# A change to a kernel

A Trainium2 kernel in raw Bass for eight cores. Each change is traced through the code before it is run; then its result is given, and at the end why.

## The inputs

The reference program's inputs, by name, type and shape, before any split over the cores:

~~~text
L0_attn_x: float32 [16, 1024, 256]
L0_attn_W_ret: float32 [256, 256]
L0_attn_b_ret: float32 [256]
L0_attn_ln1_scale: float32 [256]
L0_attn_ln1_bias: float32 [256]
L0_attn_W1: float32 [256, 1024]
L0_attn_b1: float32 [1024]
L0_attn_W2: float32 [1024, 256]
L0_attn_b2: float32 [256]
L0_attn_ln2_scale: float32 [256]
L0_attn_ln2_bias: float32 [256]
L0_ffn_W_fc: float32 [1024, 256]
L0_ffn_ln_w: float32 [1024]
L0_ffn_ln_b: float32 [1024]
L0_ffn_W_proj: float32 [256, 1024]
~~~

## The kernel

This version passes the check below. Parts that the changes do not touch are left out, as marked.

~~~python
from contextlib import ExitStack
import concourse.bass as bass
from concourse import mybir
F32 = mybir.dt.float32
F16 = mybir.dt.float16
U32 = mybir.dt.uint32
ALU = mybir.AluOpType
ACT = mybir.ActivationFunctionType
AX_X = mybir.AxisListType.X
P = 128
H = 256
F = 1024
KC = H // P
FC = F // P
TILES = 4
TOK = TILES * P
HALF = 512
NG = 4
LAG, LAG2 = 3, 3
EARLY, EARLY1 = 2, 1
SQ = 5
WARM_START, WARM_X0, WARM_PARTS, WARM_RET, WARM_SUMS, WARM_XHAT = 11, 9, 5, 7, 2, 2
NORM_SCALE = 2.0 ** 10
PART_SCALE = 2.0 ** 14
GATE_SCALE = 2.0 ** 6
EPS = 1e-5
# ... lines 27 to 30 left out
N_COLUMNS = _next
ROWS = ("s1", "bias1", "b2", "s2", "bias2")
S_RET, S_W1, S_W1_RAW, S_B1, S_BIAS1, S_W2, S_LNW, S_LNB = range(8)
S_GELU = S_W1_RAW
X0T_AT, GATES_AT, STAT1_AT, RET_AT, X2T_AT = 1, 3, 2, 5, 6
STATX_AT = 2
XHAT_AT = 2
X0T0_AT, GATES0_AT, STATX0_AT = 3, 4, 7
X1_FIRST_AT, STAT1_FIRST_AT, STATX1_AT, X2T_FIRST_AT = 1, 2, 7, 7
STAT1_LATE_AT = 5
BIAS_FIRST = 2
BELOW_AT = {1: (0, 0), 3: (0, 1), 5: (1, 0), 6: (1, 1)}
BY_VECTOR = 3
STATZ_FIRST_AT, STATZ_LAST_AT, STAT1_LAST_AT = 1, 0, 1
X2T_SECOND_AT = {1: 3, 2: 5}
CENTRE_AT, OUT_AT = 2, {2: (3, 4), 3: (3, 5)}
PARTS_AT = 5
def preln_retention_ffn_ternary_kernel(nc, x, W_ret, W1, W2, W_fcT, W_projT, columns, b_rows, out):
    B, S, _ = x.shape
    BLOCKS = B * S // TOK
    assert S == 2 * TOK and BLOCKS == 4
    LAST = BLOCKS - 1
    X1_BY_VECTOR = (0,)
    TAIL = range(1, BLOCKS)
    x_flat = x.rearrange("b s d -> (b s) d")
    out_flat = out.rearrange("b s d -> (b s) d")
    with ExitStack() as ctx:
        def sb(name, shape, dt=F32):
            return ctx.enter_context(nc.sbuf_tensor(name, shape, dt))
        def sem(name):
            return ctx.enter_context(nc.semaphore(name))
# ... lines 62 to 65 left out
        qproj = sb("qproj", [P, FC, H], F16)
        wret_raw, w1_raw = sb("wret_raw", [P, KC, H]), sb("w1_raw", [P, KC, F])
        wfc_raw, wproj_raw = sb("wfc_raw", [P, KC, F]), sb("wproj_raw", [P, FC, H])
        cols = sb("cols", [P, N_COLUMNS])
        bret_half, b1_full, gate_col = sb("bret_half", [P, KC]), sb("b1_full", [P, FC]), sb("gate_col", [P, FC])
        rows = sb("rows", [P, len(ROWS), H])
        cs_row, bp_row = sb("cs_row", [P, H]), sb("bp_row", [P, H])
        def column(name):
            return cols[:, slice(*COLUMNS[name])]
# ... lines 75 to 93 left out
        z = sb("z", [P, TILES, H])
        x1, x2 = sb("x1", [P, 2, TILES, H]), sb("x2", [P, TILES, H])
        y = sb("y", [P, 2, TILES, H])
        work = sb("work", [P, FC, TOK])
        square = sb("square", [P, SQ, TOK])
        x0T_hi, x0T_lo = sb("x0T_hi", [P, KC, TOK], F16), sb("x0T_lo", [P, KC, TOK], F16)
        xhT_hi, xhT_lo = sb("xhT_hi", [P, KC, TOK], F16), sb("xhT_lo", [P, KC, TOK], F16)
        x2T_hi, x2T_lo = sb("x2T_hi", [P, KC, TOK], F16), sb("x2T_lo", [P, KC, TOK], F16)
        ret = sb("ret", [P, 2, KC, TOK])
        g1T_hi, g1T_lo = sb("g1T_hi", [P, FC, TOK], F16), sb("g1T_lo", [P, FC, TOK], F16)
        g2T_hi, g2T_lo = sb("g2T_hi", [P, FC, TOK], F16), sb("g2T_lo", [P, FC, TOK], F16)
        scratch = [work[:, 4 * n:4 * n + 4].rearrange("p c n -> p (c n)") for n in range(2)]
        g_sum = [work[:, 2 * n:2 * n + 2] for n in range(2)]
        x1_of = [x1[:, 0], x1[:, 1], x1[:, 0], w1_raw[:, 0].rearrange("p (t n) -> p t n", n=H)]
        x2T_second = w1_raw[:, 1].bitcast(F16).rearrange("p (h c n) -> p h c n", h=2, n=TOK)
        x2T = [(x2T_hi[:], x2T_lo[:]), (x2T_second[:, 0], x2T_second[:, 1])]
        w2_raw = x1[:].rearrange("p s t n -> p (s t) n")
        w1_junk = y[:].rearrange("p s t n -> p s (t n)")
        w1_product = y[:].rearrange("p s t n -> p s (t n)")[:, 1]
        w2_junk = g2T_hi[:].rearrange("p c n -> p (c n)").bitcast(F32)
        VARIANCE = {"x": (NORM_SCALE ** -2, EPS * NORM_SCALE ** -2), "h": (NORM_SCALE ** -2, EPS),
                    "z": (1.0, EPS), "1": (NORM_SCALE ** -2, EPS * NORM_SCALE ** -2)}
        parts = wret_raw[:].rearrange("p c n -> p (c n)").bitcast(F16).rearrange("p (c m) -> p c m", m=P)
        part_rows = w1_raw[:, 0, 0:H]
        pick_cs, pick_bp = w1_raw[:, 0, H:H + P], w1_raw[:, 0, H + P:2 * H]
        LN = ("x", "h", "z", "1")
        bn = {n: sb(f"bn_{n}", [P, TILES, 6]) for n in LN}
# ... lines 121 to 126 left out
        acc = [ctx.enter_context(nc.psum_tensor(f"acc{j}", [P, 2, H], F32)) for j in range(2)]
        ring = [ctx.enter_context(nc.psum_tensor(f"ring{j}", [P, HALF], F32)) for j in range(NG)]
        front = [ctx.enter_context(nc.psum_tensor(f"front{j}", [P, HALF], F32)) for j in range(2)]
        def acc_of(b):
            if b == LAST - 1:
                return [bank[:].rearrange("p (t d) -> p t d", d=H) for bank in front]
            return [bank[:] for bank in acc]
        def transposed_to(last_x2=False):
            return [bank[:].rearrange("p t d -> p (t d)") for bank in acc] if last_x2 else [bank[:] for bank in front]
        def totals_of(b, n):
            return (acc[n][:, 0] if b == LAST - 1 else front[n])[:, 0:TILES]
        b1_sums, w2_sums, abs_sums_all = acc[1][:, 0, 0:FC], acc[1][:, 0, FC:FC + 3], acc[0][:, 0, 0:2]
        loaded = {n: sem(f"loaded_{n}") for n in ("W_ret", "W1", "W2", "W_fc", "W_proj", "cols", "rows")}
# ... lines 140 to 149 left out
        w1_product_done, w1_lo_rest = sem("w1_product_done"), sem("w1_lo_rest")
        rows_ready, abs_read, ternary_done = sem("rows_ready"), sem("abs_read"), sem("ternary_done")
        nthr_ready, signs_done = sem("nthr_ready"), sem("signs_done")
        below_done = [sem("below_done0"), sem("below_done1")]
# ... lines 154 to 177 left out
        g_totals, sq_totals, g_means, g_diff = (
            sem(n) for n in ("g_totals", "sq_totals", "g_means", "g_diff"))
        down2, centred, y_ready = sem("down2"), sem("centred"), sem("y_ready")
        x0_first = sem("x0_first")
        block = ctx.enter_context(nc.Block())
        def nth(b, per, n):
            return b * per + n
        def x0t_at(k):
            return X0T0_AT if k == 0 else X0T_AT
        def gates_at(k):
            return GATES0_AT if k == 0 else GATES_AT
        def stat1_at(k):
            return {1: STAT1_FIRST_AT, LAST: STAT1_LATE_AT}.get(k, STAT1_AT)
        def store_tiles(b):
            return 1 if b == LAST else 2
        def x2t_at(k):
            return X2T_FIRST_AT if k == 1 else X2T_AT
        def statx_at(k):
            return {0: STATX0_AT, 1: STATX1_AT}.get(k, STATX_AT)
        def early(k):
            return EARLY if k in (1, LAST) else 0
        def squares_added(b):
            return FC - 2 if b == LAST else FC - 1
        def square_home(b, c):
            return nth(b, FC - 1, c - 1) % SQ
        def runs(b):
            return 0 <= b < BLOCKS
        def loads_of(b):
            return 16 * (b // 2) if b % 2 == 0 else 16 * (b // 2 + 1)
        @block.sync
        def _(sp):
            def tokens(flat, b, first=0, tiles=TILES):
                return flat[b * TOK + first * P:b * TOK + (first + tiles) * P, :].rearrange("(t p) d -> p t d", p=P)
            def load(b):
                sp.dma_start(x_in[:, b % 2], tokens(x_flat, b)).then_inc(x_loaded[b % 2], 16)
            def weight(dst, src, name):
                sp.dma_start(dst, src.rearrange("(c p) d -> p c d", p=P)).then_inc(loaded[name], 16)
# ... lines 215 to 238 left out
        def _(pool):
# ... lines 240 to 248 left out
            def inverse_root(n, b):
                if n == "g":
                    pool.wait_ge(g_diff, nth(b, 1, 1))
                    pool.tensor_scalar(var_eps[n][:], mean_sq[:], EPS, EPS, ALU.add, ALU.max)\
                        .then_inc(eps_added[n], 1)
                else:
                    pool.wait_ge(st_ready[n], nth(b, 1, 1))
                    pool.tensor_scalar(var_eps[n][:], mv[n][:, :, 1], *VARIANCE[n], ALU.mult, ALU.add)
                    pool.tensor_scalar(neg_mean[n][:], mv[n][:, :, 0], -1.0, None, ALU.mult)\
                        .then_inc(eps_added[n], 1)
                pool.wait_ge(eps_added[n], nth(b, 1, 1))
                pool.tensor_tensor(rstd[n][:], var_eps[n][:], expo[:], ALU.pow).then_inc(rs_done[n], 1)
                pool.wait_ge(rs_done[n], nth(b, 1, 1))
            def normalise(dst, src, n, done, first=0):
                for t in range(first, TILES):
                    last = pool.tensor_scalar(dst[:, t], src[:, t], neg_mean[n][:, t:t + 1],
                                              rstd[n][:, t:t + 1], ALU.add, ALU.mult)
                last.then_inc(done, 1)
            def over_tiles(row):
                return row[:, None, :].to_broadcast([P, TILES, H])
            def w1_low(half):
                cut = slice(half * F // 2, (half + 1) * F // 2)
                pool.tensor_scalar(w1_product[:, cut], w1_raw[:, 1, cut], w1_inv[:, 1:2], None, ALU.mult)\
                    .then_inc(w1_product_done, 1)
                pool.wait_ge(w1_product_done, half + 1)
                pool.wait_ge(w1_hi_done, KC)
                pool.tensor_tensor(w1_lo[:, 1, cut], w1_product[:, cut], w1_hi[:, 1, cut], ALU.subtract)\
                    .then_inc(w1_lo_rest, 1)
            def gate_roots(b):
                inverse_root("g", b)
                pool.tensor_scalar(g_back[:], rstd["g"][:], gate_back[:, 0:1], None, ALU.mult)\
                    .then_inc(gback_ready, 1)
            def add_bias(b):
                pool.tensor_tensor(x_bias[:, b % 2], x_in[:, b % 2], over_tiles(bias2_row), ALU.add)\
                    .then_inc(xbias_ready, 1)
            def add_square(b, c):
                pool.wait_ge(squared, nth(b, FC, c + 1))
                if c > 1:
                    pool.wait_ge(sq_added, nth(b, FC - 1, c - 1))
                total = g_sum[b % 2][:, 1]
                pool.tensor_tensor(total, total, square[:, square_home(b, c)], ALU.add).then_inc(sq_added, 1)
            def first_bias(b):
                pool.wait_ge(st_ready["x"], nth(b, 1, 1))
                add_bias(b)
            def residual(b):
                pool.wait_ge(xhat_ready, nth(b, 1, 1))
                pool.tensor_tensor(h_res[:, b % 2], xhat[:], over_tiles(s1_row), ALU.mult).then_inc(hmul_done, 1)
                pool.wait_ge(hmul_done, nth(b, 1, 1))
                pool.tensor_tensor(h_res[:, b % 2], h_res[:, b % 2], over_tiles(hbias_row), ALU.add)\
                    .then_inc(hres_ready, 1)
            def x2_out(b):
                inverse_root("1", b)
                normalise(x2, x1_of[b], "1", x2_ready)
            def add_row(b):
                pool.wait_ge(x2_ready, nth(b, 1, 1))
                if b == 0:
                    pool.wait_ge(ternary_rows_ready, 2)
                pool.tensor_tensor(x1_of[b], x1_of[b], over_tiles(bp_row), ALU.add).then_inc(x1b_ready, 1)
            def pick_rows():
                pool.wait_ge(b1_ready, 1)
                pool.wait_ge(w1_lo_done, 1)
                for pick, base, step in ((pick_cs, P // 2 - 1, -1), (pick_bp, -P // 2, 1)):
                    pool.affine_select(out=pick, in_=ones[:], compare_op=ALU.is_ge, fill=0.0,
                                       base=base, pattern=[[0, P]], channel_multiplier=step).then_inc(picks_ready, 1)
            def z_normalised(k):
                inverse_root("z", k)
                normalise(x1_of[k], z, "z", zn_done)
            def z_multiplied(k):
                pool.wait_ge(zn_done, k)
                pool.tensor_tensor(x1_of[k], x1_of[k], over_tiles(s2_row), ALU.mult).then_inc(zmul_done, 1)
            def z_to_x1(k):
                pool.wait_ge(zmul_done, k)
                pool.tensor_tensor(x1_of[k], x1_of[k], x_bias[:, k % 2], ALU.add).then_inc(x1_ready, 1)
            def hidden_normalised(b):
                inverse_root("h", b)
                normalise(xhat, hs, "h", xhat_ready)
            def next_x(b):
                inverse_root("x", b)
                normalise(x0, x_in[:, b % 2], "x", x0_ready)
            def x1_out(k):
                z_normalised(k)
                z_multiplied(k)
                z_to_x1(k)
            def first_layers():
# ... lines 333 to 341 left out
                for c in range(1, FC):
                    add_square(0, c)
                x1_out(1)
                first_bias(2)
# ... lines 346 to 348 left out
                hidden_normalised(3)
                gate_roots(0)
                add_row(0)
                add_row(1)
                x1_out(2)
                residual(3)
                x2_out(2)
                add_row(2)
            def second_layers():
                add_square(1, 1)
                z_normalised(LAST)
                z_multiplied(LAST)
                for c in (2, 3):
                    add_square(1, c)
                z_to_x1(LAST)
                for c in range(4, FC):
                    add_square(1, c)
                gate_roots(1)
                x2_out(LAST)
                for c in range(1, FC):
                    add_square(2, c)
                    if c == 3:
                        add_row(LAST)
                for c in range(1, squares_added(LAST) + 1):
                    add_square(LAST, c)
                    if c == 1:
                        gate_roots(2)
                gate_roots(LAST)
            inverse_root("x", 0)
            normalise(x0, x_in[:, 0], "x", x0_ready, BY_VECTOR)
            pool.wait_ge(w1_scaled, 2)
            pool.wait_ge(sums_w1, KC)
            w1_low(0)
            inverse_root("h", 0)
            normalise(xhat, hs, "h", xhat_ready, BY_VECTOR)
            w1_low(1)
            inverse_root("x", 1)
            normalise(x0, x_in[:, 1], "x", x0_ready)
            pool.wait_ge(loaded["rows"], 16)
            add_bias(0)
            pool.wait_ge(rows_ready, 2)
            pool.wait_ge(xhat_first, 1)
            residual(0)
            first_layers()
            second_layers()
        @block.scalar
        def _(act):
            act.dma_start(cols[:], columns).then_inc(loaded["cols"], 16)
            act.wait_ge(constants, 2)
            act.activation(warm_act[:], ones[:, 0:1], ACT.Gelu_apprx_tanh)
            def high_parts(b, dst, transposed, done, banks=transposed_to()):
                for m in range(KC):
                    act.wait_ge(transposed, nth(b, KC, m + 1))
                    act.activation(dst[:, m], banks[m], ACT.Copy).then_inc(done, 1)
            def gates_tanh(b):
                for m in range(KC):
                    act.wait_ge(gates_ready, nth(b, KC, m + 1))
                    act.activation(front[m][:], front[m][:], ACT.Tanh, bias=bret_half[:, m:m + 1],
                                   scale=ret_scale[:, 0:1]).then_inc(tanh_ready, 1)
            def abs_sums(n):
                act.wait_ge(loaded[("W_fc", "W_proj")[n]], 16)
                act.activation(scratch[n], (wfc_raw, wproj_raw)[n][:].rearrange("p c d -> p (c d)"), ACT.Abs,
                               accum_out=abs_sum[:, n:n + 1]).then_inc(sums_abs, 1)
            def below(n, half):
                if (n, half) == (0, 0):
                    act.wait_ge(nthr_ready, 1)
                raw = (wfc_raw, wproj_raw)[n]
                chunks = raw.shape[1] // 2
                flat = raw[:, half * chunks:(half + 1) * chunks].rearrange("p c d -> p (c d)")
                dst = scratch[n][:, half * F:(half + 1) * F]
                act.activation(dst, flat, ACT.Sign, bias=nthr[:, n:n + 1], scale=-1.0).then_inc(signs_done, 1)
                act.wait_ge(signs_done, 2 * n + half + 1)
                act.activation(dst, dst, ACT.Relu).then_inc(below_done[n], 1)
            def w2_high(half):
                cut = slice(half * FC // 2, (half + 1) * FC // 2)
                act.activation(w2_hi[:, cut], w2_raw[:, cut], ACT.Copy, scale=part_inv[:, S_W2:S_W2 + 1])\
                    .then_inc(w2_hi_done, 1)
            def gelu_second(b, c):
                g = ring[c % NG]
                act.wait_ge(up2, nth(b, FC, c + 1))
                act.activation(g[:], g[:], ACT.Gelu, scale=1.0 / NORM_SCALE).then_inc(gelu2, 1)
# ... lines 430 to 439 left out
            def start_sum(b):
                if b >= 2:
                    act.wait_ge(g_totals, nth(b - 2, 1, 1))
                act.activation(g_sum[b % 2][:, 0], ring[0][:], ACT.Copy).then_inc(g_started, 1)
            def gelu_and_high(k, c):
                g = ring[c % NG]
                act.wait_ge(up1, nth(k, FC, c + 1))
                act.activation(g[:], g[:], ACT.Gelu_apprx_tanh, bias=b1_full[:, c:c + 1],
                               scale=w1_scale[:, 0:1]).then_inc(gelu1, 1)
                act.wait_ge(gelu1, nth(k, FC, c + 1))
                act.activation(g1T_hi[:, c], g[:], ACT.Copy, scale=part_inv[:, S_GELU:S_GELU + 1])\
                    .then_inc(g1_hi, 1)
            def step(k):
                for c in range(FC):
                    if runs(k):
                        gelu_and_high(k, c)
                    if k == 0 and c == 0:
                        w2_high(1)
                    if c == x0t_at(k) and runs(k + 1):
                        high_parts(k + 1, x0T_hi, x0_transposed, x0_hi)
                    if k == 0 and c in BELOW_AT:
                        below(*BELOW_AT[c])
                    if c == gates_at(k) and runs(k + 1):
                        gates_tanh(k + 1)
                    if c == x2t_at(k) and k in (1, 2):
                        high_parts(k - 1, x2T[(k - 1) % 2][0], x2_transposed, x2_hi)
                for c in range(FC):
                    if k == 1:
                        second(k - 1, c)
                    if c == (XHAT_AT if k == 1 else 0) and runs(k + 1):
                        high_parts(k + 1, xhT_hi, xh_transposed, xh_hi)
            def second(b, c):
                gelu_second(b, c)
                act.wait_ge(gelu2, nth(b, FC, c + 1))
                act.activation(g2T_hi[:, c], ring[c % NG][:], ACT.Copy, scale=gate_col[:, c:c + 1])\
                    .then_inc(g2_hi, 1)
                squares(b, c)
                if c == 0:
                    start_sum(b)
            def second_layers():
                for b in TAIL:
                    for c in range(FC):
                        second(b, c)
                        if c == X2T_SECOND_AT.get(b):
                            high_parts(b + 1, x2T[(b + 1) % 2][0], x2_transposed, x2_hi, transposed_to(b + 1 == LAST))
# ... lines 485 to 514 left out
        def _(dve):
            count = [0]
            def go(instruction):
                count[0] += 1
                instruction.then_inc(dve_setup, 1)
            def settle():
                dve.wait_ge(dve_setup, count[0])
            def link(instruction):
                go(instruction)
                settle()
            def small_columns():
                dve.wait_ge(loaded["cols"], 16)
                for n, name in enumerate(("b1", "bias1", "ln_w", "ln_b")):
                    go(dve.tensor_reduce(out=small[:, n:n + 1], in_=column(name), axis=AX_X, op=ALU.max,
                                         apply_absolute_value=True))
                go(dve.tensor_tensor(s1_sq[:], column("s1"), column("s1"), ALU.mult))
                link(dve.tensor_scalar(bret_half[:], column("b_ret"), 0.5, None, ALU.mult))
                go(dve.tensor_tensor(sq_sum[:, S_B1:S_BIAS1 + 1], small[:, 0:2], small[:, 0:2], ALU.mult))
                link(dve.tensor_tensor(sq_sum[:, S_LNW:S_LNB + 1], small[:, 2:4], small[:, 2:4], ALU.mult))
            def power_roots(n, squares):
                link(dve.tensor_scalar(sq_all[:, n], squares, 2.0 ** -120, 4.0, ALU.max, ALU.mult))
                link(dve.tensor_scalar(root[:, n].bitcast(U32), sq_all[:, n].bitcast(U32), 1, 0x7F800000,
                                       ALU.logical_shift_right, ALU.bitwise_and))
                link(dve.reciprocal(ipow2[:, n], root[:, n]))
            def powers(n, done, value):
                dve.tensor_scalar(part_inv[:, n], ipow2[:, n], PART_SCALE * 2.0 ** -64, None, ALU.mult)\
                    .then_inc(done, 1)
                link(dve.tensor_scalar(pow2[:, n], root[:, n], 2.0 ** 64, None, ALU.mult))
                dve.wait_ge(done, value)
            def retention_scale():
                dve.wait_ge(totals_ret, 1)
                power_roots(slice(S_RET, S_RET + 1), ring[0][:, 0:1])
                powers(slice(S_RET, S_RET + 1), ret_scaled, 1)
                dve.tensor_scalar(ret_scale[:], pow2[:, S_RET:S_RET + 1], 0.5 / (NORM_SCALE * PART_SCALE), None,
                                  ALU.mult).then_inc(ret_scaled, 1)
            def retention_low():
                dve.wait_ge(wret_hi_done, 1)
                dve.scalar_tensor_tensor(wret_lo[:], wret_raw[:], part_inv[:, S_RET:S_RET + 1], wret_hi[:],
                                         ALU.mult, ALU.subtract).then_inc(wret_lo_done, 1)
            def w1_squares():
                dve.wait_ge(sums_w1, KC)
                link(dve.tensor_tensor(w1s_sq[:], w1_sq[:], s1_sq[:], ALU.mult))
                for n, src in ((S_W1, w1s_sq), (S_W1_RAW, w1_sq)):
                    dve.tensor_reduce(out=sq_sum[:, n:n + 1], in_=src[:], axis=AX_X, op=ALU.add)\
                        .then_inc(squares_w1, 1)
            def w1_root():
                dve.wait_ge(totals_w1, 1)
                power_roots(slice(S_W1, S_W1 + 1), ring[2][:, 0:1])
            def w1_scales():
                powers(slice(S_W1, S_W1 + 1), w1_scaled, 1)
                dve.tensor_scalar(w1_inv[:], column("s1"), part_inv[:, S_W1:S_W1 + 1], None, ALU.mult)\
                    .then_inc(w1_scaled, 1)
                link(dve.tensor_scalar(w1_scale[:], pow2[:, S_W1:S_W1 + 1], 1.0 / (NORM_SCALE * PART_SCALE), None,
                                       ALU.mult))
            def w1_low():
                dve.wait_ge(w1_hi_done, 1)
                dve.scalar_tensor_tensor(w1_lo[:, 0], w1_raw[:, 0], w1_inv[:, 0:1], w1_hi[:, 0],
                                         ALU.mult, ALU.subtract).then_inc(w1_lo_done, 1)
            def hidden_sums():
                go(dve.tensor_copy(sq_all[:, S_W1_RAW:S_BIAS1 + 1], ring[2][:, 1:4]))
                go(dve.tensor_copy(w1s_total[:], ring[2][:, 0:1]))
# ... lines 576 to 587 left out
            def thresholds():
                dve.wait_ge(totals_abs, 1)
                dve.tensor_scalar(thr[:], abs_sums_all, 0.5 / (H * F), 0.5e-6, ALU.mult, ALU.add)\
                    .then_inc(abs_read, 1)
                dve.wait_ge(abs_read, 1)
                dve.tensor_scalar(nthr[:], thr[:], -1.0, None, ALU.mult).then_inc(nthr_ready, 1)
            def w2_scales():
                go(dve.tensor_scalar(gate_back[:], pow2[:, S_LNW:S_LNW + 1], 1.0 / GATE_SCALE, None, ALU.mult))
                go(dve.tensor_scalar(lnb_back[:], pow2[:, S_LNB:S_LNB + 1], 1.0 / GATE_SCALE, None, ALU.mult))
                go(dve.tensor_scalar(gate_col[:], column("ln_w"), ipow2[:, S_LNW:S_LNW + 1],
                                     GATE_SCALE * 2.0 ** -64, ALU.mult, ALU.mult))
                go(dve.tensor_scalar(lnb_scaled[:], column("ln_b"), ipow2[:, S_LNB:S_LNB + 1],
                                     GATE_SCALE * 2.0 ** -64, ALU.mult, ALU.mult))
                link(dve.tensor_scalar(w2_scale[:], pow2[:, S_W2:S_W2 + 1], pow2[:, S_GELU:S_GELU + 1],
                                       PART_SCALE ** -2, ALU.mult, ALU.mult))
            def w2_low(half):
                dve.wait_ge(w2_hi_done, half + 1)
                cut = slice(half * FC // 2, (half + 1) * FC // 2)
                dve.scalar_tensor_tensor(w2_lo[:, cut], w2_raw[:, cut], part_inv[:, S_W2:S_W2 + 1], w2_hi[:, cut],
                                         ALU.mult, ALU.subtract).then_inc(w2_lo_done, 1)
            def bias_rows():
                dve.wait_ge(loaded["rows"], 16)
                dve.tensor_scalar(s1_row, s1_row, 1.0 / NORM_SCALE, None, ALU.mult).then_inc(rows_ready, 1)
                dve.tensor_tensor(hbias_row, hbias_row, b2_row, ALU.add).then_inc(rows_ready, 1)
            def ternary(n, half):
                raw, dst = ((wfc_raw, qfc), (wproj_raw, qproj))[n]
                cut = slice(half * raw.shape[1] // 2, (half + 1) * raw.shape[1] // 2)
                flat, flat_dst = (t[:, cut].rearrange("p c d -> p (c d)") for t in (raw, dst))
                dve.wait_ge(below_done[n], half + 1)
                dve.scalar_tensor_tensor(flat_dst, flat, thr[:, n:n + 1], scratch[n][:, half * F:(half + 1) * F],
                                         ALU.is_gt, ALU.subtract).then_inc(ternary_done, 1)
            def three_parts():
                dve.memset(parts, 0.0).then_inc(parts_zeroed, 1)
# ... lines 621 to 631 left out
                for _, at, left in sources:
                    dve.tensor_tensor(parts[:, :, at + 2], left, parts[:, :, at + 1], ALU.subtract)\
                        .then_inc(parts_ready, 1)
            def copy_parts():
                dve.wait_ge(part_sums, 1)
                dve.tensor_copy(part_rows, front[0][:, 0:H]).then_inc(parts_copied, 1)
            def ternary_rows():
                dve.wait_ge(part_totals, 1)
                dve.tensor_copy(cs_row[:], front[1][:, 0:H]).then_inc(ternary_rows_ready, 1)
                dve.tensor_scalar(bp_row[:], front[1][:, H:2 * H], lnb_back[:, 0:1], None, ALU.mult)\
                    .then_inc(ternary_rows_ready, 1)
            setup_parts = {(0, 0): [lambda: w2_low(1), bias_rows], (0, 1): [three_parts],
                           (0, 4): [lambda: ternary(0, 0), lambda: ternary(0, 1)],
                           (1, 4): [lambda: ternary(1, 0)], (1, 6): [lambda: ternary(1, 1)]}
            def aggregate(n, b):
                dve.wait_ge(bn_done[n], nth(b, 1, 1))
                for t in range(TILES):
                    last = dve.bn_aggr(mv[n][:, t], bn[n][:, t])
                last.then_inc(st_ready[n], 1)
            def moments(n, src):
                for t in range(TILES):
                    last = dve.bn_stats(bn[n][:, t], src[:, t])
                last.then_inc(bn_done[n], 1)
            def statistics(n, b, src):
                moments(n, src)
                aggregate(n, b)
            def moments_x(b):
                dve.wait_ge(x_loaded[b % 2], loads_of(b))
                moments("x", x_in[:, b % 2])
            def aggregate_x(b):
                if b > 0:
                    dve.wait_ge(x0_ready, nth(b - 1, 1, 1))
                aggregate("x", b)
            def normalise(b, dst, src, n, done, tiles=TILES):
                dve.wait_ge(rs_done[n], nth(b, 1, 1))
                for t in range(tiles):
                    last = dve.tensor_scalar(dst[:, t], src[:, t], mv[n][:, t, 0:1],
                                             rstd[n][:, t:t + 1], ALU.subtract, ALU.mult)
                last.then_inc(done, 1)
            def low_parts(b, dst_hi, dst_lo, hi_done, lo_done, banks=transposed_to()):
                for m in range(KC):
                    dve.wait_ge(hi_done, nth(b, KC, m + 1))
                    dve.tensor_tensor(dst_lo[:, m], banks[m], dst_hi[:, m], ALU.subtract).then_inc(lo_done, 1)
            def scan(b, chunks=range(KC)):
                for m in chunks:
                    dve.wait_ge(tanh_ready, nth(b, KC, m + 1))
                    dve.tensor_tensor_scan(ret[:, b % 2, m], halves[:], front[m][:],
                                           -2.0 if b % 2 == 0 else ret[:, 0, m, TOK - 1:TOK],
                                           ALU.mult, ALU.add).then_inc(scan_ready, 1)
            def residual_in(b):
                for j in range(2):
                    dve.wait_ge(ret_back, nth(b, 2, j + 1))
                    dve.scalar_tensor_tensor(hs[:, 2 * j:2 * j + 2].rearrange("p t d -> p (t d)"),
                                             front[j][:], NORM_SCALE / 4,
                                             x0[:, 2 * j:2 * j + 2].rearrange("p t d -> p (t d)"),
                                             ALU.mult, ALU.add).then_inc(hs_ready, 1)
                dve.wait_ge(hs_ready, nth(b, 2, 2))
                statistics("h", b, hs)
            def gate_means(b):
                dve.wait_ge(g_totals, nth(b, 1, 1))
                total = totals_of(b, 0)
                dve.tensor_scalar(neg_mean_g[:], total, -1.0 / F, None, ALU.mult).then_inc(g_means, 1)
                dve.wait_ge(g_means, nth(b, 2, 1))
                dve.scalar_tensor_tensor(mean2[:], total, -1.0 / F, neg_mean_g[:], ALU.mult, ALU.mult)\
                    .then_inc(g_means, 1)
            def variance_g(b):
                dve.wait_ge(sq_totals, nth(b, 1, 1))
                dve.wait_ge(g_means, nth(b, 2, 2))
                dve.scalar_tensor_tensor(mean_sq[:], totals_of(b, 1), 1.0 / F, mean2[:], ALU.mult, ALU.subtract)\
                    .then_inc(g_diff, 1)
            def centre(b, first=0, tiles=TILES):
                if first == 0:
                    dve.wait_ge(g_means, nth(b, 2, 2))
                    dve.wait_ge(down2, nth(b, 1, 1))
                for t in range(first, first + tiles):
                    product = acc_of(b)[t // 2][:, t % 2]
                    last = dve.scalar_tensor_tensor(y[:, 0, t] if b == 0 else product, cs_row[:],
                                                    neg_mean_g[:, t:t + 1], product, ALU.mult, ALU.add)
                if first + tiles == TILES:
                    last.then_inc(centred, 1)
            def finish_out(b, j):
                dve.wait_ge(gback_ready, nth(b, 1, 1))
                dve.wait_ge(x1b_ready, nth(b, 1, 1))
                dve.wait_ge(centred, nth(b, 1, 1))
                if b >= 2 and j == 0:
                    dve.wait_ge(y_stored[b % 2], 2 * 16 * (b // 2))
                for t in (2 * j, 2 * j + 1):
                    src = y[:, 0, t] if b == 0 else acc_of(b)[t // 2][:, t % 2]
                    dve.scalar_tensor_tensor(y[:, b % 2, t], src, g_back[:, t:t + 1],
                                             x1_of[b][:, t], ALU.mult, ALU.add).then_inc(y_ready, 1)
            def add_gates(b, c):
                if c == 1:
                    dve.wait_ge(g_started, nth(b, 1, 1))
                else:
                    dve.wait_ge(g_added, nth(b, FC - 1, c - 1))
                dve.wait_ge(squared, nth(b, FC, c + 1))
                total = g_sum[b % 2][:, 0]
                dve.tensor_tensor(total, ring[c % NG][:], total, ALU.add).then_inc(g_added, 1)
            def low_gates(b, c):
                if c == 0:
                    dve.wait_ge(g_started, nth(b, 1, 1))
                else:
                    dve.wait_ge(squared, nth(b, FC, c + 1))
                dve.scalar_tensor_tensor(g2T_lo[:, c], ring[c % NG][:], gate_col[:, c:c + 1],
                                         g2T_hi[:, c], ALU.mult, ALU.subtract).then_inc(g2_lo, 1)
            def first_out(k):
                dve.wait_ge(hres_ready, nth(k, 1, 1))
                for j in range(2):
                    dve.wait_ge(down1, nth(k, 2, j + 1))
                    dve.scalar_tensor_tensor(z[:, 2 * j:2 * j + 2], acc[j][:], w2_scale[:, 0:1],
                                             h_res[:, k % 2, 2 * j:2 * j + 2], ALU.mult, ALU.add)\
                        .then_inc(z_ready, 1)
            def statistics_z(k):
                dve.wait_ge(z_ready, nth(k, 2, 2))
                statistics("z", k, z)
            def statistics_1(k):
                dve.wait_ge(x1_ready, nth(k, 1, 1))
                statistics("1", k, x1_of[k])
            def first_normalised(k):
                x1_k = x1_of[k]
                dve.wait_ge(st_ready["z"], nth(k, 1, 1))
                for t in range(TILES):
                    last = dve.scalar_tensor_tensor(x1_k[:, t], z[:, t], mv["z"][:, t, 0:1], s2_row,
                                                    ALU.subtract, ALU.mult)
                last.then_inc(z_shifted, 1)
                dve.wait_ge(z_shifted, X1_BY_VECTOR.index(k) + 1)
                dve.wait_ge(rs_done["z"], nth(k, 1, 1))
                dve.wait_ge(xbias_ready, nth(k, 1, 1))
                for t in range(TILES):
                    last = dve.scalar_tensor_tensor(x1_k[:, t], x1_k[:, t], rstd["z"][:, t:t + 1],
                                                    x_bias[:, k % 2, t], ALU.mult, ALU.add)
                last.then_inc(x1_ready, 1)
            def second_layers():
                for b in TAIL:
                    for c in range(FC):
                        low_gates(b, c)
                        if c > 0:
                            add_gates(b, c)
                        if b > 1 and c == 0:
                            gate_means(b - 1)
                        if b > 1 and c == CENTRE_AT:
                            variance_g(b - 1)
                            centre(b - 1)
                        if b == 1 and c == STATZ_LAST_AT:
                            statistics_z(LAST)
                        if b == 2 and c == STAT1_LAST_AT:
                            statistics_1(LAST)
                        if b > 1:
                            for j in range(2):
                                if c == OUT_AT[b][j]:
                                    finish_out(b - 1, j)
                        if c == X2T_SECOND_AT.get(b):
                            low_parts(b + 1, *x2T[(b + 1) % 2], x2_hi, x2_lo, transposed_to(b + 1 == LAST))
                gate_means(LAST)
                centre(LAST, 0, 1)
                variance_g(LAST)
                centre(LAST, 1, TILES - 1)
                for j in range(2):
                    finish_out(LAST, j)
            def step(k):
                if k == 2:
                    gate_means(k - 2)
                    variance_g(k - 2)
                    centre(k - 2)
                for c in range(FC):
                    if runs(k):
                        dve.wait_ge(g1_hi, nth(k, FC, c + 1))
                        dve.scalar_tensor_tensor(g1T_lo[:, c], ring[c % NG][:], part_inv[:, S_GELU:S_GELU + 1],
                                                 g1T_hi[:, c], ALU.mult, ALU.subtract).then_inc(g1_lo, 1)
                    if c == x0t_at(k) and runs(k + 1):
                        low_parts(k + 1, x0T_hi, x0T_lo, x0_hi, x0_lo)
                    if c == gates_at(k) and runs(k + 1):
                        scan(k + 1)
                    if k == 1 and c == X1_FIRST_AT:
                        first_normalised(k - 1)
                    if c == stat1_at(k) and runs(k - 1):
                        statistics_1(k - 1)
                    for part in setup_parts.get((k, c), ()):
                        part()
                    if c == RET_AT and runs(k + 1):
                        residual_in(k + 1)
                    if c == x2t_at(k) and k in (1, 2):
                        low_parts(k - 1, *x2T[(k - 1) % 2], x2_hi, x2_lo)
                    if c == statx_at(k) and runs(k + 2):
                        moments_x(k + 2)
                        aggregate_x(k + 2)
                if k in (0, 2):
                    low_parts(k + 1, xhT_hi, xhT_lo, xh_hi, xh_lo)
                first_out(k)
                if k == 1:
                    for c in range(FC):
                        low_gates(k - 1, c)
                        if c > 0:
                            add_gates(k - 1, c)
                        if c == STATZ_FIRST_AT:
                            statistics_z(k)
                        if c == XHAT_AT:
                            low_parts(k + 1, xhT_hi, xhT_lo, xh_hi, xh_lo)
                        if c == PARTS_AT:
                            copy_parts()
                    ternary_rows()
                if k == 2:
                    for j in range(2):
                        finish_out(k - 2, j)
                if k in (0, 2):
                    statistics_z(k)
            small_columns()
            for j in range(2):
                dve.wait_ge(x_first[j], 16)
                for t in (2 * j, 2 * j + 1):
                    last = dve.bn_stats(bn["x"][:, t], x_in[:, 0, t])
            last.then_inc(bn_done["x"], 1)
            aggregate_x(0)
            retention_scale()
            normalise(0, x0, x_in[:, 0], "x", x0_first, BY_VECTOR)
            retention_low()
# ... lines 848 to 868 left out
        def _(pe):
            def keep_warm(n, bank=acc[0][:].rearrange("p t d -> p (t d)")):
                for j in range(n):
                    pe.matmul(bank, warm[:, 0:P], warm[:], start=True, stop=True)
            def transposes(src, done, banks=transposed_to()):
                for m in range(KC):
                    for t in range(TILES):
                        last = pe.transpose(banks[m][:, t * P:(t + 1) * P], src[:, t, m * P:(m + 1) * P], ident[:])
                    last.then_inc(done, 1)
            def over_partitions(dst, src, done):
                pe.matmul(dst, ones[:], src, start=True, stop=True).then_inc(done, 1)
            def bias_products(c0, c1):
                for c in range(c0, c1):
                    for kc in range(KC):
                        last = pe.matmul(b1_sums[:, c:c + 1], w1_raw[:, kc, c * P:(c + 1) * P],
                                         column("bias1")[:, kc:kc + 1], start=(kc == 0), stop=(kc == KC - 1))
                if c1 == FC:
                    last.then_inc(b1_products, 1)
            def products(dst, parts, first=True, last=True, **kw):
                for n, (lhsT, rhs) in enumerate(parts):
                    mm = pe.matmul(dst, lhsT, rhs, start=first and n == 0, stop=last and n == len(parts) - 1, **kw)
                return mm
# ... lines 891 to 900 left out
            def retention_back(b):
                for j in range(2):
                    for m in range(KC):
                        if j == 0:
                            pe.wait_ge(scan_ready, nth(b, KC, m + 1))
                        for t in (2 * j, 2 * j + 1):
                            mm = pe.transpose(front[j][:, (t % 2) * H + m * P:(t % 2) * H + (m + 1) * P],
                                              ret[:, b % 2, m, t * P:(t + 1) * P], ident[:])
                    mm.then_inc(ret_back, 1)
            def gates_read(b, c):
                if c == 0:
                    pe.wait_ge(g_started, nth(b, 1, 1))
                else:
                    pe.wait_ge(g_added, nth(b, FC - 1, c))
                pe.wait_ge(squared, nth(b, FC, c + 1))
                pe.wait_ge(g2_lo, nth(b, FC, c + 1))
# ... lines 917 to 945 left out
            def up_second(b, c):
                if c >= NG:
                    gates_read(b, c - NG)
                elif b > 1:
                    gates_read(b - 1, c + NG)
                if b == 0 and c == 0:
                    pe.wait_ge(ternary_done, 4)
                products(ring[c % NG][:], [
                    (qfc[:, kc, c * P:(c + 1) * P], part[:, kc])
                    for kc in range(KC) for part in x2T[b % 2]]).then_inc(up2, 1)
            def totals(b, n):
                parts_of = [g_sum[b % 2][:, n]]
                if n == 0:
                    pe.wait_ge(g_added, nth(b, FC - 1, FC - 1))
                else:
                    pe.wait_ge(sq_added, nth(b, FC - 1, squares_added(b)))
                    if squares_added(b) < FC - 1:
                        pe.wait_ge(squared, nth(b, FC, FC))
                        parts_of.append(square[:, square_home(b, FC - 1)])
                for t in range(TILES):
                    for j, part in enumerate(parts_of):
                        last = pe.matmul(totals_of(b, n)[:, t:t + 1], part[:, t * P:(t + 1) * P], ones[:, 0:1],
                                         start=(j == 0), stop=(j == len(parts_of) - 1))
                last.then_inc((g_totals, sq_totals)[n], 1)
            def down_second(b, c):
                pe.wait_ge(g2_lo, nth(b, FC, c + 1))
                for t in range(TILES):
                    toks = slice(t * P, (t + 1) * P)
                    mm = products(acc_of(b)[t // 2][:, t % 2], ((g2T_hi[:, c, toks], qproj[:, c]),
                                                          (g2T_lo[:, c, toks], qproj[:, c])),
                                  first=c == 0 and t % 2 == 0, last=c == FC - 1, skip_group_check=True)
                if c == FC - 1:
                    mm.then_inc(down2, 1)
            def part_products():
                pe.wait_ge(xh_lo, nth(2, KC, KC))
                pe.wait_ge(parts_ready, 2)
                for c in range(FC):
                    last = pe.matmul(front[0][:, 0:H], parts[:, c], qproj[:, c], start=(c == 0), stop=(c == FC - 1))
                last.then_inc(part_sums, 1)
            def part_rows_out():
                pe.wait_ge(picks_ready, 2)
                pe.wait_ge(parts_copied, 1)
                pe.matmul(front[1][:, 0:H], pick_cs, part_rows, start=True, stop=True)
                pe.matmul(front[1][:, H:2 * H], pick_bp, part_rows, start=True, stop=True)\
                    .then_inc(part_totals, 1)
            def starts_early(k):
                return k == 2
            def step(k):
                for c in range(FC + LAG):
                    if c < FC and runs(k) and not (c < EARLY1 and starts_early(k)):
                        up_first(k, c)
                    if c >= LAG and runs(k):
                        if c == LAG and k == 2:
                            pe.wait_ge(centred, nth(k - 2, 1, 1))
                        if k == 0 and c == LAG:
                            pe.wait_ge(b1_ready, 1)
# ... lines 1002 to 1030 left out
                    if 0 <= ahead < early(k):
                        b = 0 if k == 1 else 1
                        if ahead == 0:
                            pe.wait_ge(x2_lo, nth(b, KC, KC))
# ... lines 1035 to 1053 left out
            def second_layers():
                chunks = [(b, c) for b in TAIL for c in range(FC)]
                for n in range(EARLY, len(chunks) + LAG2):
                    if n >= LAG2:
                        done, c_done = chunks[n - LAG2]
                    if n < len(chunks) and chunks[n][1] > 0:
                        up_second(*chunks[n])
                    if n >= LAG2 and c_done == 0 and done > 1:
                        totals(done - 1, 1)
                    if n >= LAG2:
                        if c_done == 0:
                            if done == 1:
                                pe.wait_ge(z_ready, nth(LAST, 2, 2))
                            else:
                                pe.wait_ge(g_diff, nth(done - 1, 1, 1))
                        if c_done == FC - 1:
                            if done == LAST:
                                pe.wait_ge(y_ready, nth(LAST - 1, TILES, TILES))
                                totals(LAST, 1)
                            else:
                                totals(done, 0)
                        down_second(done, c_done)
                    if n < len(chunks):
                        b, c = chunks[n]
                        if c == 0:
                            pe.wait_ge(x2_lo, nth(b, KC, KC))
                            up_second(b, c)
                        if c == X2T_SECOND_AT.get(b):
                            pe.wait_ge(x2_ready, nth(b + 1, 1, 1))
                            if b + 1 == LAST:
                                pe.wait_ge(y_ready, nth(1, TILES, TILES))
                            transposes(x2, x2_transposed, transposed_to(b + 1 == LAST))
                totals(LAST, 0)
            pe.wait_ge(constants, 1)
            keep_warm(WARM_START)
            pe.wait_ge(constants, 6)
            pe.wait_ge(sums_ret, 1)
            over_partitions(ring[0][:, 0:1], sq_sum[:, S_RET:S_RET + 1], totals_ret)
            keep_warm(WARM_X0)
            pe.wait_ge(x0_first, 1)
            pe.wait_ge(x0_ready, 1)
            transposes(x0, x0_transposed)
            keep_warm(WARM_PARTS)
            pe.wait_ge(wret_lo_done, 1)
            gates(0)
# ... lines 1099 to 1119 left out
CORES = 8
AS_THEY_ARE = ("L0_attn_W_ret", "L0_attn_W1", "L0_attn_W2")
TRANSPOSED = ("L0_ffn_W_fc", "L0_ffn_W_proj")
AS_COLUMNS = ("L0_attn_b_ret", "L0_attn_ln1_scale", "L0_attn_ln1_bias", "L0_attn_b1", "L0_ffn_ln_w", "L0_ffn_ln_b")
AS_ROWS = ("L0_attn_ln1_scale", "L0_attn_ln1_bias", "L0_attn_b2", "L0_attn_ln2_scale", "L0_attn_ln2_bias")
def kernel(**inputs):
# ... lines 1126 to 1137 left out
    args = [nc.dram_tensor(name + "_dram", a.shape, F32, kind="ExternalInput").ap() for name, a in in_maps[0].items()]
    out = nc.dram_tensor("out_dram", in_maps[0]["x"].shape, F32, kind="ExternalOutput").ap()
# ... lines 1140 to 1144 left out
~~~

## The check

Each version is built for the chip and then run in the instruction-level simulator with its race detector on. The run must end, and the outputs must be finite and agree with the reference within bounds. A version can fail by a data race, a semaphore race, a deadlock, NaN or inf, wrong values, a read of memory that it has not written, or a refusal by the build. The simulator fills memory that was never written with NaN and refuses most reads of bytes that still belong to an earlier tile.

## Change 1, to the kernel above

~~~diff
--- before.py
+++ after.py
@@ -41,9 +41,10 @@
 BIAS_FIRST = 2
 BELOW_AT = {1: (0, 0), 3: (0, 1), 5: (1, 0), 6: (1, 1)}
 BY_VECTOR = 3
-STATZ_FIRST_AT, STATZ_LAST_AT, STAT1_LAST_AT = 1, 0, 1
-X2T_SECOND_AT = {1: 3, 2: 5}
-CENTRE_AT, OUT_AT = 2, {2: (3, 4), 3: (3, 5)}
+STATZ_FIRST_AT, STATZ_LAST_AT, STAT1_LAST_AT = 1, 0, 3
+X2T_SECOND_AT = {1: 3, 2: 6}
+VARIANCE_AT, CENTRE_AT, OUT_AT = 1, 2, {2: (3, 4), 3: (3, 5)}
+OUT_FIRST_AT = (1, 2)
 PARTS_AT = 5
 def preln_retention_ffn_ternary_kernel(nc, x, W_ret, W1, W2, W_fcT, W_projT, columns, b_rows, out):
     B, S, _ = x.shape
@@ -104,7 +105,7 @@
         g2T_hi, g2T_lo = sb("g2T_hi", [P, FC, TOK], F16), sb("g2T_lo", [P, FC, TOK], F16)
         scratch = [work[:, 4 * n:4 * n + 4].rearrange("p c n -> p (c n)") for n in range(2)]
         g_sum = [work[:, 2 * n:2 * n + 2] for n in range(2)]
-        x1_of = [x1[:, 0], x1[:, 1], x1[:, 0], w1_raw[:, 0].rearrange("p (t n) -> p t n", n=H)]
+        x1_of = [x1[:, 0], x1[:, 1], wproj_raw[:, 0:TILES], w1_raw[:, 0].rearrange("p (t n) -> p t n", n=H)]
         x2T_second = w1_raw[:, 1].bitcast(F16).rearrange("p (h c n) -> p h c n", h=2, n=TOK)
         x2T = [(x2T_hi[:], x2T_lo[:]), (x2T_second[:, 0], x2T_second[:, 1])]
         w2_raw = x1[:].rearrange("p s t n -> p (s t) n")
@@ -358,11 +359,9 @@
                 add_square(1, 1)
                 z_normalised(LAST)
                 z_multiplied(LAST)
-                for c in (2, 3):
+                for c in range(2, FC):
                     add_square(1, c)
                 z_to_x1(LAST)
-                for c in range(4, FC):
-                    add_square(1, c)
                 gate_roots(1)
                 x2_out(LAST)
                 for c in range(1, FC):
@@ -384,6 +383,7 @@
             w1_low(1)
             inverse_root("x", 1)
             normalise(x0, x_in[:, 1], "x", x0_ready)
+            pool.wait_ge(ternary_done, 2)
             pool.wait_ge(loaded["rows"], 16)
             add_bias(0)
             pool.wait_ge(rows_ready, 2)
@@ -641,7 +641,7 @@
                 dve.tensor_scalar(bp_row[:], front[1][:, H:2 * H], lnb_back[:, 0:1], None, ALU.mult)\
                     .then_inc(ternary_rows_ready, 1)
             setup_parts = {(0, 0): [lambda: w2_low(1), bias_rows], (0, 1): [three_parts],
-                           (0, 4): [lambda: ternary(0, 0), lambda: ternary(0, 1)],
+                           (0, 2): [lambda: ternary(0, 0)], (0, 3): [lambda: ternary(0, 1)],
                            (1, 4): [lambda: ternary(1, 0)], (1, 6): [lambda: ternary(1, 1)]}
             def aggregate(n, b):
                 dve.wait_ge(bn_done[n], nth(b, 1, 1))
@@ -699,16 +699,14 @@
                 dve.wait_ge(g_means, nth(b, 2, 2))
                 dve.scalar_tensor_tensor(mean_sq[:], totals_of(b, 1), 1.0 / F, mean2[:], ALU.mult, ALU.subtract)\
                     .then_inc(g_diff, 1)
-            def centre(b, first=0, tiles=TILES):
-                if first == 0:
-                    dve.wait_ge(g_means, nth(b, 2, 2))
-                    dve.wait_ge(down2, nth(b, 1, 1))
-                for t in range(first, first + tiles):
+            def centre(b):
+                dve.wait_ge(g_means, nth(b, 2, 2))
+                dve.wait_ge(down2, nth(b, 1, 1))
+                for t in range(TILES):
                     product = acc_of(b)[t // 2][:, t % 2]
                     last = dve.scalar_tensor_tensor(y[:, 0, t] if b == 0 else product, cs_row[:],
                                                     neg_mean_g[:, t:t + 1], product, ALU.mult, ALU.add)
-                if first + tiles == TILES:
-                    last.then_inc(centred, 1)
+                last.then_inc(centred, 1)
             def finish_out(b, j):
                 dve.wait_ge(gback_ready, nth(b, 1, 1))
                 dve.wait_ge(x1b_ready, nth(b, 1, 1))
@@ -769,8 +767,9 @@
                             add_gates(b, c)
                         if b > 1 and c == 0:
                             gate_means(b - 1)
+                        if b > 1 and c == VARIANCE_AT:
+                            variance_g(b - 1)
                         if b > 1 and c == CENTRE_AT:
-                            variance_g(b - 1)
                             centre(b - 1)
                         if b == 1 and c == STATZ_LAST_AT:
                             statistics_z(LAST)
@@ -783,9 +782,8 @@
                         if c == X2T_SECOND_AT.get(b):
                             low_parts(b + 1, *x2T[(b + 1) % 2], x2_hi, x2_lo, transposed_to(b + 1 == LAST))
                 gate_means(LAST)
-                centre(LAST, 0, 1)
                 variance_g(LAST)
-                centre(LAST, 1, TILES - 1)
+                centre(LAST)
                 for j in range(2):
                     finish_out(LAST, j)
             def step(k):
@@ -806,6 +804,10 @@
                         first_normalised(k - 1)
                     if c == stat1_at(k) and runs(k - 1):
                         statistics_1(k - 1)
+                    if k == LAST:
+                        for j in range(2):
+                            if c == OUT_FIRST_AT[j]:
+                                finish_out(0, j)
                     for part in setup_parts.get((k, c), ()):
                         part()
                     if c == RET_AT and runs(k + 1):
@@ -830,9 +832,6 @@
                         if c == PARTS_AT:
                             copy_parts()
                     ternary_rows()
-                if k == 2:
-                    for j in range(2):
-                        finish_out(k - 2, j)
                 if k in (0, 2):
                     statistics_z(k)
             small_columns()
@@ -1070,8 +1069,7 @@
                             if done == LAST:
                                 pe.wait_ge(y_ready, nth(LAST - 1, TILES, TILES))
                                 totals(LAST, 1)
-                            else:
-                                totals(done, 0)
+                            totals(done, 0)
                         down_second(done, c_done)
                     if n < len(chunks):
                         b, c = chunks[n]
@@ -1083,7 +1081,6 @@
                             if b + 1 == LAST:
                                 pe.wait_ge(y_ready, nth(1, TILES, TILES))
                             transposes(x2, x2_transposed, transposed_to(b + 1 == LAST))
-                totals(LAST, 0)
             pe.wait_ge(constants, 1)
             keep_warm(WARM_START)
             pe.wait_ge(constants, 6)
~~~

### Trace

1. The hunks in order.
 - Constants: STAT1_LAST_AT goes 1 to 3, X2T_SECOND_AT[2] goes 5 to 6, and VARIANCE_AT=1 and OUT_FIRST_AT=(1,2) are new.
 - `x1_of[2]` moves from `x1[:, 0]` to `wproj_raw[:, 0:TILES]`.
 - Pool: all of block 1's squares precede `z_to_x1(LAST)`. A new `pool.wait_ge(ternary_done, 2)` stands before `add_bias(0)`.
 - Vector: `ternary(0,0)` and `ternary(0,1)` move from (0,4) to (0,2) and (0,3). `centre` is no longer split. `variance_g(b-1)` moves from c=2 to c=1. In the tail it precedes the whole `centre(LAST)`. `finish_out(0, j)` moves from the end of step 2 to step 3, c=1 and 2.
 - PE: `totals(LAST, 0)` moves before `down_second(LAST, 7)`.

2. `x1_of[2]`: shape and old readers. `wproj_raw` is [P, 8, 256] F32, so 0:4 gives [P, 4, 256], the shape of `x1[:, 0]`, in SBUF, legal for Pool. Is the raw weight still being read? Scalar reads it in `abs_sums(1)` and in `below(1, ·)` at k=0, c=5 and 6. Vector reads it in `ternary(1,0)` and `ternary(1,1)` at (1,4) and (1,6), after `below_done[1]` reaches 1 and 2. The first new write is Pool's `z_normalised(2)`, behind `st_ready["z"]` >= 3. Vector issues that at the end of step 2, after both ternaries on its strict FIFO. The wait on `st_ready["z"]` covers the old readers. Later users read `qproj`, a separate tensor.

3. `finish_out(0)` after `x1_out(2)`. Formerly block 2 overwrote `x1[:, 0]`; does Pool now destroy block 0's residual before step 3? It writes `wproj_raw` instead, and `x1_of[1]` and `x1_of[3]` are other memory, so `x1[:, 0]` survives. The source `y[:, 0]` is written by `centre(0)` and next by `finish_out(2)` in the tail. `g_back` is rewritten by `gate_roots(1)`, which needs `g_diff` >= 2 from `variance_g(1)` at tail (2,1), later on Vector. `acc` is not read for b=0, so PE may reuse it in step 3.

4. Can the moved `finish_out(0)` hang? It waits for `gback_ready` 1, `x1b_ready` 1 and `centred` 1. Pool runs `gate_roots(0)` and `add_row(0)` before `x1_out(2)`. They need `g_diff` 1 (start of Vector step 2), `x2_ready` 1 and `ternary_rows_ready` 2 (end of Vector step 1). `hidden_normalised(3)`, ahead of them, needs `residual_in(3)` from step 2. None needs Vector step 3. `y_ready` still reaches 4 before block 1 adds its four, so PE's wait for 8 means the same bytes.

5. The new Pool wait. Does Vector need Pool's later work before raising `ternary_done` to 2? `ternary(0,0)` at (0,2) needs `below_done[0]` 1, raised by Scalar at c=1. `ternary(0,1)` at (0,3) needs 2. Scalar's c=3 runs gelu(0,3), then `high_parts(1)` for x0, then `below(0,1)`. `high_parts(1)` needs `x0_transposed` for block 1, hence `x0_ready` 2, which Pool raises just before the new wait. Block 0's `xhat_ready` also precedes it. `bias_rows` needs only a load. `hres_ready` 1 is wanted only in `first_out(0)`, after the chunk loop. No cycle shows. `up_first`, `down_first`, PE's `step` and `three_parts` are partly left out.

6. Counts on `ternary_done`: one producer, Vector, in the order (0,0), (0,1), (1,0), (1,1). Pool's 2 and PE's 4 in `up_second(0,0)` can each be met one way only. `scratch[0]` overlaps `g_sum`, whose first write follows `up2` and so `ternary_done` 4.

7. `variance_g` at c=1, b=2. It waits for `sq_totals` 2, from `totals(1,1)`, which PE issues at n=(2,3), after `up_second(2,3)`. That needs `gates_read(1,7)`: `g_added` 14, `squared` 16, `g2_lo` 16, all block 1. `totals(1,1)` itself needs `sq_added` 14, now all added before `z_to_x1(LAST)`. PE passes n=(2,1) and (2,2), with `totals(1,0)` and `down_second(1,7)`, on block 1 data. So Vector (2,1) is released. PE's `down_second(2,0)` then waits for `g_diff` 2 before writing `front`, whose totals Vector has read. For b=3, `totals(2,0)` comes at n=(3,2) and `totals(2,1)` at n=(3,3), each needing only block 2's gates; Vector at (3,0) and (3,1) follows. `down_second(3,0)` writes `acc` only after `g_diff` 3.

8. Pool's order against the square slots. `z_to_x1(LAST)` waits on block 1's squares, and `statistics_1(LAST)` is now at (2,3). Does Scalar run out of five slots first? With 14 adds done, block 2's squares take indices 14 to 18 (c=1 to 5). Index 19 (c=6) needs `add_square(2,1)`, behind `gate_roots(1)` and `x2_out(LAST)`. Those need Vector (2,1) and (2,3), which need Scalar only through c=3. Scalar is not yet blocked then. The `squares` body is left out, so this takes reuse after five.

9. X2T at (2,6). PE at n=(2,6) waits for `x2_ready` 4 and `y_ready` 8. `finish_out(1, ·)` at (2,3) and (2,4) supplies the 8, after `statistics_1(LAST)` at (2,3). Its `gback_ready` 2 precedes `x2_out(LAST)` on Pool. Earlier `up_second(2,6)` needs `gates_read(2,2)`, satisfied by Vector (2,2). Scalar and Vector both process the transpose at c=6, and `up_second(3,0)` waits for `x2_lo` 8. The `acc` banks are free, since `y_ready` 8 covers `finish_out(1)`'s reads. `x2`'s old reader, the block 2 transpose, is closed by the earlier `x2_lo` chain.

10. The tail of PE and Vector. PE waits for `y_ready` 12, then runs `totals(3,1)` into `front[1]`, `totals(3,0)` into `front[0]`, then `down_second(3,7)` into `acc`. `y_ready` 12 closes reads of block 2 in `front`; `finish_out(2, ·)` at c=3 and 5 does not need this point. `totals(3,0)` needs `g_added` 28, from Vector (3,7), for which `up_second(3,7)` is already issued. Vector's `gate_means` and `variance_g` read `front` while PE fills `acc`: different banks. Matmuls complete in order, and `g_totals` follows both totals. `centre(LAST)` waits for `down2` 4, so it does not touch `acc` early.

11. Same-engine reads after writes. The Trainium skill's Vector page says the DRAIN does not make such a read safe. `variance_g` waits on `g_means` 2b+2 for `mean2`, `centre` waits on it for `neg_mean_g`, and `finish_out` waits on `centred`. The unsplit `centre` increments once per block, so `centred` still reaches b+1.

12. Weighing. The riskiest new access is Pool's write of `x1_of[2]` over `wproj_raw[:, 0:4]`. It is closed by `pool.wait_ge(st_ready[n], nth(b, 1, 1))` in `inverse_root("z", 2)`. The next risk is the new Pool wait forming a cycle, and the printed order closes it. No fault is found, so the forecast is a pass. The remaining doubt lies in the omitted `squares`, `step` and stores.

Verdict before the run: it passes the check (chance of passing: 85 in 100).

### Result

The version passed the check. It also gave the right result on a Trainium2 chip.

## Why change 1 passed

A near version failed with a data race:

~~~text
RaceCondition: Single-core race (core 0)
WRITE(x1) without proper synchronization with prior op READ(x1) which is DVE instruction #274, but this WRITE is only synchronized with DVE instructions through #271.
Prior Instruction I-1294 : DVE TensorScalarPtr wait:S[centred]>=1 out=[dt.float32@y_set:[[2048, 128], [1, 256]]] in=[dt.float32@y_set:[[2048, 128], [1, 256]], dt.float32@g_back_set:[[4, 128], [1, 1]], dt.float32@x1_set:[[2048, 128], [1, 256]]] op0=AluOpType.mult reverse0=False op1=AluOpType.add reverse1=False apply_transpose=False is_tensor_scalar_addr=False is_scalar_tensor_tensor=True is_tensor_tensor_scan=False negate_second_output=False  update:S[y_ready]++1
[cut]
~~~

From that version to this one:

~~~diff
--- before.py
+++ after.py
@@ -106,5 +106,5 @@
         scratch = [work[:, 4 * n:4 * n + 4].rearrange("p c n -> p (c n)") for n in range(2)]
         g_sum = [work[:, 2 * n:2 * n + 2] for n in range(2)]
-        x1_of = [x1[:, 0], x1[:, 1], x1[:, 0], w1_raw[:, 0].rearrange("p (t n) -> p t n", n=H)]
+        x1_of = [x1[:, 0], x1[:, 1], wproj_raw[:, 0:TILES], w1_raw[:, 0].rearrange("p (t n) -> p t n", n=H)]
         x2T_second = w1_raw[:, 1].bitcast(F16).rearrange("p (h c n) -> p h c n", h=2, n=TOK)
         x2T = [(x2T_hi[:], x2T_lo[:]), (x2T_second[:, 0], x2T_second[:, 1])]
~~~

The change moves `finish_out(0, j)` from the end of Vector step 2 to step 3, c=1 and 2. There it still reads block 0's residual, `x1_of[0] = x1[:, 0]`.

Pool starts `z_normalised(2)` once `st_ready["z"]` reaches 3, a count Vector raises in `statistics_z(2)` at the end of step 2. In the kernel before the change, `finish_out(0, j)` stood ahead of `statistics_z(k)`, so that wait covered its reads. After the move it does not.

The line that keeps this right is `x1_of = [x1[:, 0], x1[:, 1], wproj_raw[:, 0:TILES], ...]`: block 2's result no longer lands on `x1[:, 0]`. The raw weight in those four chunks was last read by `ternary(1, 0)` in step 1, before that same `st_ready["z"]` increment; `ternary(1, 1)` reads chunks 4 to 7.

The near version differs only in this line and keeps `x1[:, 0]` for block 2. Its message names the prior read as DVE #274, waiting for `centred` and updating `y_ready`, which is `finish_out(0, j)`. The write to `x1` is ordered only through #271. The printed part of the message does not name the writer. The code gives Pool's `z_normalised(2)`, the first write to `x1[:, 0]` behind `st_ready["z"]` 3. The numbers fit: after the last `bn_aggr` of `statistics_z(2)`, Vector computes `g1T_lo` for c=0 and c=1 of step 3, and the third compute instruction is the first of `finish_out(0, 0)`. The deciding rule comes from the code and the message: a wait orders only Vector work up to its increment, so a read issued afterwards needs another wait or other memory.

The trace in hindsight. The forecast was right. Steps 2 and 3 decided it: the new home for block 2 spares block 0's residual, and the `st_ready["z"]` wait covers the old weight readers.

Step 3 has a slip. It says `y[:, 0]` is written "by `centre(0)` and next by `finish_out(2)`", but `finish_out(0, j)` itself writes `y[:, 0]` in place, as the message's operands show. The conclusion stands.

Step 8 rested on the left-out `squares`, and step 5 partly on left-out PE code. The passing check and chip run settle that this version neither hangs nor gives wrong values there. Recounted waits, such as `g_added` 14 and 28, `y_ready` 8 and 12 and square index 19, agree with the code.

To carry over. When a read is moved past the statistics whose increment releases another engine, check whether that engine then overwrites the memory still to be read. If the buffer is relocated instead, check that the same increment follows the last readers of its new home.
